# A change to a kernel

A Trainium2 kernel in Tile. Each change is traced through the code before it is run; then its result is given, and at the end why.

## The inputs

From the reference program:

~~~python
kernel_name = 'mk_adj_seq_d2_adj_512_3ed22e'
def setup_inputs(seed: int = 0):
    np.random.seed(seed)
    _w = jnp.asarray
    def _rec_inputs():
        import jax
        import jax.numpy as jnp
        _gk = jax.random.key(seed)
        x = 7.22e-05 + 1 * jax.random.normal(jax.random.fold_in(_gk, 1), (64, 256, 512), jnp.float32)
        _a = jax.random.bernoulli(jax.random.fold_in(_gk, 2), 0.03125, (64, 256, 256))
        _a = jnp.logical_or(_a, jnp.swapaxes(_a, -1, -2))
        _a = jnp.logical_or(_a, jnp.eye(256, dtype=bool))
        _af = _a.astype(jnp.float32)
        adj = _af
        return x, adj
    x, adj = _rec_inputs()
    def _L0_gnn_setup():
        import jax, jax.numpy as jnp
        import numpy as np
        BS, N, H = (8, 2048, 512)
        NEG_INF = -1000000000.0
        LEAKY_SLOPE = 0.01
        key = jax.random.key(seed)
        ks = jax.random.split(key, 8)
        feats = jax.random.normal(ks[0], (BS, N, H), dtype=jnp.float32)
        adj = jax.random.randint(ks[1], (BS, N, N), 0, 2).astype(jnp.float32)
        adj = jnp.maximum(adj, jnp.eye(N, dtype=jnp.float32)[None])
        s = 1.0 / np.sqrt(H)
        return {'feats': feats, 'adj_mat': adj, 'fc_w': jax.random.normal(ks[2], (H, H), dtype=jnp.float32) * s, 'fc_b': jax.random.normal(ks[3], (H,), dtype=jnp.float32) * s, 'q_w': jax.random.normal(ks[4], (1, H), dtype=jnp.float32) * s, 'q_b': jax.random.normal(ks[5], (1,), dtype=jnp.float32) * s, 'k_w': jax.random.normal(ks[6], (1, H), dtype=jnp.float32) * s, 'k_b': jax.random.normal(ks[7], (1,), dtype=jnp.float32) * s}
    _L0_gnn_all = _L0_gnn_setup()
    _L0_gnn_in = {k: v for k, v in _L0_gnn_all.items() if k in ('fc_w', 'fc_b', 'q_w', 'q_b', 'k_w', 'k_b', )}
    del _L0_gnn_all
    def _L1_gnn_setup():
        import jax, jax.numpy as jnp
        import numpy as np
        NUM_HEADS = 8
        EPS = 1e-09
        key = jax.random.key(seed)
        ks = jax.random.split(key, 8)
        B, N, D = (2, 2048, 512)
        s = 1.0 / np.sqrt(D)
        x = jax.random.normal(ks[0], (B, N, D), dtype=jnp.float32)
        adjacency = jax.random.uniform(ks[1], (B, N, N), dtype=jnp.float32)
        W_q = jax.random.normal(ks[2], (D, D), dtype=jnp.float32) * s
        W_k = jax.random.normal(ks[3], (D, D), dtype=jnp.float32) * s
        W_v = jax.random.normal(ks[4], (D, D), dtype=jnp.float32) * s
        b_q = jnp.zeros((D,), jnp.float32)
        b_k = jnp.zeros((D,), jnp.float32)
        b_v = jnp.zeros((D,), jnp.float32)
        w_g = jax.random.normal(ks[5], (2 * D,), dtype=jnp.float32) * (1.0 / np.sqrt(2 * D))
        b_g = jnp.zeros((), jnp.float32)
        return {'x': x, 'adjacency': adjacency, 'W_q': W_q, 'b_q': b_q, 'W_k': W_k, 'b_k': b_k, 'W_v': W_v, 'b_v': b_v, 'w_g': w_g, 'b_g': b_g}
    _L1_gnn_all = _L1_gnn_setup()
    _L1_gnn_in = {k: v for k, v in _L1_gnn_all.items() if k in ('W_q', 'b_q', 'W_k', 'b_k', 'W_v', 'b_v', 'w_g', 'b_g', )}
    del _L1_gnn_all
    return {
        "x": x,
        "adj": adj,
        "L0_gnn_fc_w": _L0_gnn_in["fc_w"],
        "L0_gnn_fc_b": _L0_gnn_in["fc_b"],
        "L0_gnn_q_w": _L0_gnn_in["q_w"],
        "L0_gnn_q_b": _L0_gnn_in["q_b"],
        "L0_gnn_k_w": _L0_gnn_in["k_w"],
        "L0_gnn_k_b": _L0_gnn_in["k_b"],
        "L1_gnn_W_q": _L1_gnn_in["W_q"],
        "L1_gnn_b_q": _L1_gnn_in["b_q"],
        "L1_gnn_W_k": _L1_gnn_in["W_k"],
        "L1_gnn_b_k": _L1_gnn_in["b_k"],
        "L1_gnn_W_v": _L1_gnn_in["W_v"],
        "L1_gnn_b_v": _L1_gnn_in["b_v"],
        "L1_gnn_w_g": _L1_gnn_in["w_g"],
        "L1_gnn_b_g": _L1_gnn_in["b_g"],
    }
~~~

## The kernel

This version passes the check below. Parts that the changes do not touch are left out, as marked.

~~~python
from contextlib import ExitStack
import concourse.bass as bass
import concourse.tile as tile
from concourse import act_sets
from concourse import mybir
from concourse.bass import ts
from concourse.masks import make_identity
from concourse._compat import with_exitstack
F32 = mybir.dt.float32
I32 = mybir.dt.int32
# ... lines 11 to 17 stand in the diff
@with_exitstack
def kernel_body(
    ctx: ExitStack,
    tc: tile.TileContext,
    x: bass.AP,
    adj: bass.AP,
# ... lines 24 to 34 left out
    b_v: bass.AP,
    w_g: bass.AP,
    b_g: bass.AP,
    out: bass.AP,
):
    nc = tc.nc
# ... lines 41 to 47 stand in the diff
    T = GP * TPG
    TOK = GP * N
    NG = NB // GP
    SCALE = 1.0 / HD**0.5
    HALF = D // 2
    xf = x.rearrange("b n d -> (b n) d")
    af = adj.rearrange("b n m -> (b n) m")
    of = out.rearrange("b n d -> (b n) d")
    const = ctx.enter_context(tc.tile_pool(name="const", bufs=1))
    both = [i for i, a in enumerate(act_sets.SETS) if a.name == "natural_log_exp_and_others"]
    nc.scalar.add_instruction(
        mybir.InstLoadActFuncSet(
            name=nc.get_next_instruction_name(), act_func_set_id=both[0], ins=[], outs=[]
        )
    )
    ident = const.tile([P, P], F32, tag="ident", name="ident")
# ... lines 64 to 76 stand in the diff
        t = pool.tile([P, NC, D], F32, tag=tag, name=tag)
        nc.scalar.dma_start(t, src.rearrange("(c p) d -> p c d", p=P))
        return t
    def transposed_weights(w, pool, psum):
        t = pool.tile([P, NC, D], F32, tag="fcT", name="fcT")
        for hc in range(NC):
            pt = psum.tile([P, 512], F32, tag="bank", name=f"pfc_{hc}")
            for oc in range(NC):
                nc.tensor.transpose(pt[:, ts(oc, P)], w[:, oc, ts(hc, P)], ident)
            nc.vector.tensor_copy(t[:, hc, :], pt)
        return t
    wk_row = const.tile([P, D], F32, tag="wk_row", name="wk_row")
# ... lines 89 to 102 stand in the diff
            )
            psc = main.enter_context(
                tc.tile_pool(name="psc", bufs=2, space=bass.MemoryType.PSUM)
            )
            def bank(name):
# ... lines 108 to 130 stand in the diff
            wq_sb = weights(W_q, "wq", wts)
# ... lines 132 to 141 stand in the diff
                for c in range(NC):
                    nc.vector.tensor_copy(w_b[:, c, :], col[:, c : c + 1].to_broadcast([P, P]))
                pw = bank(f"pw_{n}")
                for oc in range(NC):
                    nc.tensor.matmul(
                        pw, lhsT=w_b[:, oc, :], rhs=fc_nat[:, oc, :],
                        start=(oc == 0), stop=(oc == NC - 1),
                    )
                nc.vector.tensor_copy(w_row, pw)
                pk = bank(f"pk_{n}")
                for oc in range(NC):
                    nc.tensor.matmul(
                        pk[:, 0:1], lhsT=w_b[:, oc, :], rhs=fcb_col[:, oc : oc + 1],
# ... lines 155 to 160 stand in the diff
                a11, a12, a21, a22 = (block(w, f, o) for o, f in ((0, 0), (0, 1), (1, 0), (1, 1)))
                s = wts.tile([P, 3, 2, HALF], F32, tag=f"{name}_s", name=f"{name}_s")
                nc.vector.tensor_tensor(s[:, 1], a11, a21, ALU.subtract)
                nc.vector.tensor_tensor(a21, a21, a22, ALU.add)
                nc.vector.tensor_tensor(s[:, 0], a21, a11, ALU.subtract)
                nc.vector.tensor_tensor(s[:, 2], a12, s[:, 0], ALU.subtract)
                return {1: a11, 2: a12, 3: s[:, 2], 4: a22, 5: a21, 6: s[:, 0], 7: s[:, 1]}
# ... lines 168 to 178 stand in the diff
                    self.rows, self.bias = rows, bias
                def add(self, n, dst, start):
                    l, r = (self.b[n], self.a[n]) if self.rows else (self.a[n], self.b[n])
                    for m in range(2):
                        for k in range(2):
                            nc.tensor.matmul(
                                dst[:, m, :], lhsT=l[:, k, ts(m, P)], rhs=r[:, k, :],
                                start=(start and m == 0 and k == 0), stop=(m == 1 and k == 1),
                                skip_group_check=True,
                            )
                def fresh(self, n):
                    dst = bank(f"{self.name}_{n}").rearrange("p (m k) -> p m k", m=2)
                    self.add(n, dst, True)
                    return dst
                def read(self, dst, src, o):
                    if self.bias is None:
                        nc.scalar.copy(dst, src)
                        return
                    for m in range(2):
                        nc.scalar.activation(
                            dst[:, m], src[:, m], AF.Identity,
                            bias=self.bias[:, 2 * o + m : 2 * o + m + 1],
                        )
                def keep(self, src, o, n):
                    s = four.tile([P, 2, HALF], F32, tag="s", name=f"{self.name}_s{n}")
# ... lines 204 to 218 stand in the diff
                def p7(self):
                    self.r2 = self.fresh(7)
# ... lines 221 to 237 stand in the diff
                    super().__init__(name, a, b, out, True)
                    self.to, self.recip = to, r
                def keep(self, src, o, n):
                    k = n // 4
                    s = four.tile([P, 2, HALF], F32, tag="s", name=f"{self.name}_s{n}")
                    for m in range(2):
                        nc.scalar.mul(s[:, m], src[:, m], self.recip[:, TPG * k + m : TPG * k + m + 1])
                    nc.gpsimd.tensor_tensor(s, s, self.out(o, k), ALU.add)
                    return s
                def sum(self, o, k, src, s):
                    dst = self.to(o, k)
                    for m in range(2):
                        nc.vector.scalar_tensor_tensor(
# ... lines 251 to 258 stand in the diff
            a_k = blocks_of_weights(wk_sb, "wk")
            def dot_rows(src, w_row, init, dst, name):
                junk = one.tile([P, D], F32, tag="junk", name=name)
                nc.vector.tensor_tensor_reduce(
                    out=junk, in0=src, in1=w_row, scale=1.0, scalar=init,
                    op0=ALU.mult, op1=ALU.add, accum_out=dst,
                )
# ... lines 266 to 306 stand in the diff
                        nc.tensor.transpose(
# ... lines 308 to 338 stand in the diff
                    nc.vector.reciprocal(
                        recip0[:, self.g, :], pt.rearrange("p (t r) -> p t r", t=T)[:, :, 0]
# ... lines 341 to 346 stand in the diff
                            nc.tensor.matmul(
                                y[:, ts(gr, N)], lhsT=self.x[:, gr * TPG + j, ts(c, P)],
                                rhs=self.e0[:, gr, j, :],
# ... lines 350 to 404 stand in the diff
                        for pr in range(2):
                            for par in range(2):
                                rows = slice(par * HD, (par + 1) * HD)
                                nc.tensor.matmul(
                                    sc[:, par, pr, :],
                                    lhsT=self.kT[rows, 2 * hg + pr, ts(t, P)],
                                    rhs=self.qT[rows, 2 * hg + pr, ts(gr, N)],
                                    start=True,
                                    stop=True,
# ... lines 414 to 527 stand in the diff
        fc_nat = weights(fc_w, "gfc", pool)
        with tc.tile_pool(name="gwps", bufs=2, space=bass.MemoryType.PSUM) as wps:
            fcT = transposed_weights(fc_nat, pool, wps)
        with tc.For_i(0, NG, 1) as g, ExitStack() as stack:
            one = stack.enter_context(tc.tile_pool(name="gone", bufs=1))
            ps = stack.enter_context(
                tc.tile_pool(name="gps", bufs=4, space=bass.MemoryType.PSUM)
            )
            def bank(name):
                return ps.tile([P, 512], F32, tag="gbank", name=name)
# ... lines 538 to 557 left out
            def dots(src, w_row, init, name):
                dst = tile_of([T], name)
                for t in range(T):
                    junk = tile_of([D], "gjunk")
                    nc.vector.tensor_tensor_reduce(
                        out=junk, in0=src[:, t, :], in1=w_row, scale=1.0, scalar=init,
                        op0=ALU.mult, op1=ALU.add, accum_out=dst[:, t : t + 1],
                    )
                return dst
# ... lines 567 to 591 left out
                nc.vector.tensor_tensor(fpg[:, t, :], pf, w["fcb_row"], ALU.add)
# ... lines 593 to 643 left out
                nc.vector.tensor_tensor(v[:, t, :], pp, w["bv_row"], ALU.add)
            og = tile_of([T, D], "gog")
            for t in range(T):
                j0 = (t // TPG) * TPG
                for h in range(NH):
# ... lines 649 to 665 left out
                    for j in range(TPG):
                        nc.tensor.matmul(
                            o[:, 0:HD], lhsT=eT[:, ts(j, P)], rhs=v[:, j0 + j, ts(h, HD)],
                            start=(j == 0), stop=(j == TPG - 1),
                        )
                    nc.vector.scalar_tensor_tensor(
                        og[:, t, ts(h, HD)], o[:, 0:HD], s1, x1[:, t, ts(h, HD)],
                        ALU.mult, ALU.add,
# ... lines 674 to 685 stand in the diff
    "L1_gnn_W_q", "L1_gnn_b_q", "L1_gnn_W_k", "L1_gnn_b_k", "L1_gnn_W_v", "L1_gnn_b_v",
    "L1_gnn_w_g", "L1_gnn_b_g",
# ... lines 688 to 696 left out
    arrays, args = {}, []
# ... lines 698 to 703 left out
    for i, (shape, dtype) in enumerate(_OUTS):
# ... lines 705 to 711 left out
~~~

## The check

Each version is built for the chip and then run in the instruction-level simulator with its race detector on. The run must end, and the outputs must be finite and agree with the reference within bounds. A version can fail by a data race, a semaphore race, a deadlock, NaN or inf, wrong values, a read of memory that it has not written, or a refusal by the build. The simulator fills memory that was never written with NaN and refuses most reads of bytes that still belong to an earlier tile. Tile gives a tile its slot at its first write; tiles of one tag take their slots in the order in which the code first writes them, while other ready work may be reordered; a deadlock over slots is found when the kernel is built.

## Change 1, to the kernel above

~~~diff
--- before.py
+++ after.py
@@ -11,7 +11,7 @@
 AF = mybir.ActivationFunctionType
 ALU = mybir.AluOpType
 AX = mybir.AxisListType
-PE = mybir.EngineType.PE
+ENGINES = {getattr(mybir.EngineType, e) for e in ("PE", "DVE", "Activation", "Pool", "SP")}
 P = 128
 LOWEST = -3.4028234663852886e38
 R_LOW, R_HIGH = 1e-20, 1e25
@@ -41,7 +41,7 @@
     NB, N, D = x.shape
     NH = 8
     HD = D // NH
-    HA = HD + 1
+    RS = P // 4
     NC = D // P
     TPG = N // P
     GP = 2
@@ -64,13 +64,13 @@
     make_identity(nc, ident)
     eps = const.tile([P, 1], F32, tag="eps", name="eps")
     nc.gpsimd.memset(eps, 1e-9)
-    def column(src, tag):
-        t = const.tile([P, NC], F32, tag=tag, name=tag)
+    def column(src, tag, pool=const):
+        t = pool.tile([P, NC], F32, tag=tag, name=tag)
         nc.scalar.dma_start(t, src.rearrange("(c p) -> p c", p=P))
         return t
-    def row(src, tag):
+    def row(src, tag, pool=const):
         n = src.shape[0]
-        t = const.tile([P, n], F32, tag=tag, name=tag)
+        t = pool.tile([P, n], F32, tag=tag, name=tag)
         nc.scalar.dma_start(t, src.unsqueeze(0).to_broadcast([P, n]))
         return t
     def weights(src, tag, pool):
@@ -89,14 +89,13 @@
     wq_row = const.tile([P, D], F32, tag="wq_row", name="wq_row")
     kqc = const.tile([P, 2], F32, tag="kqc", name="kqc")
     recip0 = const.tile([P, NG, T], F32, tag="recip0", name="recip0")
-    recip1 = const.tile([P, NG, T, NH], F32, tag="recip1", name="recip1")
+    recip1 = const.tile([P, NG, 4, 8], F32, tag="recip1", name="recip1")
     def fast():
         main = ExitStack()
         with main:
             one = main.enter_context(tc.tile_pool(name="one", bufs=1))
             wts = main.enter_context(tc.tile_pool(name="wts", bufs=1))
             two = main.enter_context(tc.tile_pool(name="two", bufs=2))
-            three = main.enter_context(tc.tile_pool(name="three", bufs=3))
             four = main.enter_context(tc.tile_pool(name="four", bufs=4))
             ps = main.enter_context(
                 tc.tile_pool(name="ps", bufs=4, space=bass.MemoryType.PSUM)
@@ -108,23 +107,22 @@
                 return ps.tile([P, 512], F32, tag="bank", name=name)
             def pair(name):
                 return psc.tile([P, 2, 512], F32, tag="pair", name=name)
-            def load(g):
+            def load_adj(g):
+                a_sb = one.tile([P, T, N], F32, tag="adj", name=f"adj_{g}")
+                nc.sync.dma_start(a_sb, af[ts(g, TOK), :].rearrange("(t p) m -> p t m", p=P))
+                return a_sb
+            def load_x(g):
                 x_sb = one.tile([P, T, D], F32, tag="x", name=f"x_{g}")
                 nc.sync.dma_start(x_sb, xf[ts(g, TOK), :].rearrange("(t p) d -> p t d", p=P))
-                a_sb = one.tile([P, T, N], F32, tag="adj", name=f"adj_{g}")
-                nc.sync.dma_start(a_sb, af[ts(g, TOK), :].rearrange("(t p) m -> p t m", p=P))
-                return x_sb, a_sb
-            loaded = {0: load(0)}
-            v = const.tile([P, T, NH, HA], F32, tag="v", name="v")
-            nc.gpsimd.memset(v[:, :, :, HD:HA], 1.0)
-            ones = const.tile([P, P // T], F32, tag="ones", name="ones")
+                return x_sb
+            x_0, adj_0 = load_x(0), load_adj(0)
+            ones = const.tile([P, RS], F32, tag="ones", name="ones")
             nc.gpsimd.memset(ones, 1.0)
             fc_nat = one.tile([P, T, D], F32, tag="xT", name="fc_nat")
             nc.scalar.dma_start(fc_nat, fc_w.rearrange("(c p) h -> p c h", p=P))
             kw_col = column(k_w.rearrange("a h -> (a h)"), "kw_col")
             qw_col = column(q_w.rearrange("a h -> (a h)"), "qw_col")
             fcb_col = column(fc_b, "fcb_col")
-            fcb_row = row(fc_b, "fcb_row")
             qb = row(q_b, "qb")
             kb = row(k_b, "kb")
             wv_sb = weights(W_v, "wv", wts)
@@ -132,10 +130,10 @@
             wk_sb = weights(W_k, "wk", wts)
             bq_col = column(b_q, "bq_col")
             bk_col = column(b_k, "bk_col")
-            bv_row = row(b_v, "bv_row")
-            wga_row = row(w_g[0:D], "wga_row")
             wgc_row = row(w_g[D : 2 * D], "wgc_row")
-            bg = row(b_g, "bg")
+            out_row = row(b_v, "out_row")
+            fcb_row = four.tile([P, D], F32, tag="s", name="fcb_row")
+            nc.scalar.dma_start(fcb_row, fc_b.unsqueeze(0).to_broadcast([P, D]))
             fcT = transposed_weights(fc_nat, wts, ps)
             for n, (col, w_row, b) in enumerate(((kw_col, wk_row, kb), (qw_col, wq_row, qb))):
                 w_b = one.tile([P, NC, P], F32, tag="e0", name=f"w_b{n}")
@@ -155,6 +153,25 @@
                         start=(oc == 0), stop=(oc == NC - 1),
                     )
                 nc.vector.tensor_tensor(kqc[:, n : n + 1], pk[:, 0:1], b, ALU.add)
+            for wt, b in ((wq_sb, bq_col), (wk_sb, bk_col)):
+                pb = bank(f"pb_{b.name}")
+                for dc in range(NC):
+                    for c in range(NC):
+                        nc.tensor.matmul(
+                            pb[:, dc : dc + 1], lhsT=wt[:, c, ts(dc, P)], rhs=fcb_col[:, c : c + 1],
+                            start=(c == 0), stop=(c == NC - 1),
+                        )
+                nc.vector.tensor_tensor(b, pb[:, 0:NC], b, ALU.add)
+            f_b = one.tile([P, NC, P], F32, tag="e0", name="f_b")
+            for c in range(NC):
+                nc.vector.tensor_copy(f_b[:, c, :], fcb_col[:, c : c + 1].to_broadcast([P, P]))
+            pb = bank("pb_row")
+            for c in range(NC):
+                nc.tensor.matmul(
+                    pb, lhsT=f_b[:, c, :], rhs=wv_sb[:, c, :], start=(c == 0), stop=(c == NC - 1)
+                )
+            nc.vector.tensor_tensor(out_row, pb, out_row, ALU.add)
+            nc.vector.tensor_tensor(out_row, out_row, fcb_row, ALU.add)
             def block(w, r, c):
                 return w[:, 2 * r : 2 * r + 2, c * HALF : (c + 1) * HALF]
             def blocks_of_weights(w, name):
@@ -168,11 +185,10 @@
             def blocks_of_tokens(xT, name):
                 b11, b12, b21, b22 = (block(xT, f, k) for f, k in ((0, 0), (0, 1), (1, 0), (1, 1)))
                 s = one.tile([P, 4, 2, N], F32, tag="tb", name=name)
-                nc.vector.tensor_tensor(s[:, 0], b12, b11, ALU.subtract)
-                nc.vector.tensor_tensor(s[:, 1], b22, s[:, 0], ALU.subtract)
-                nc.vector.tensor_tensor(s[:, 2], b22, b12, ALU.subtract)
-                nc.vector.tensor_tensor(s[:, 3], b21, s[:, 1], ALU.subtract)
-                return {1: b11, 2: b21, 3: b22, 4: s[:, 3], 5: s[:, 0], 6: s[:, 1], 7: s[:, 2]}
+                sums = ((b12, b11), (b22, s[:, 0]), (b22, b12), (b21, s[:, 1]))
+                def issue(n):
+                    nc.vector.tensor_tensor(s[:, n], *sums[n], ALU.subtract)
+                return {1: b11, 2: b21, 3: b22, 4: s[:, 3], 5: s[:, 0], 6: s[:, 1], 7: s[:, 2]}, issue
             class Product:
                 def __init__(self, name, a, b, out, rows, bias=None):
                     self.name, self.a, self.b, self.out = name, a, b, out
@@ -204,15 +220,14 @@
                     self.read(s, src, o)
                     return s
                 def sum(self, o, k, src, s):
-                    dst = self.out(o, k)
-                    if len(dst.shape) == 4:
-                        src, s = (y.rearrange("p m (h d) -> p m h d", d=HD) for y in (src, s))
-                    nc.vector.tensor_tensor(dst, src, s, ALU.add)
+                    nc.vector.tensor_tensor(self.out(o, k), src, s, ALU.add)
                 def p1(self):
                     self.r = self.fresh(1)
                     self.s1 = self.keep(self.r, 0, 1)
                 def p2(self):
-                    self.sum(0, 0, self.fresh(2), self.s1)
+                    self.r1 = self.fresh(2)
+                def sum_00(self):
+                    self.sum(0, 0, self.r1, self.s1)
                 def p6(self):
                     self.add(6, self.r, False)
                     self.s2 = self.keep(self.r, 1, 2)
@@ -221,17 +236,14 @@
                 def p5(self):
                     self.add(5, self.r, False)
                     self.s4 = self.keep(self.r, 1, 4)
+                def sum_11(self):
                     self.sum(1, 1, self.r2, self.s4)
                 def p3(self):
                     self.add(3, self.r, False)
-                    self.last(0, 1, self.r)
-                def last(self, o, k, src):
-                    dst = self.out(o, k)
-                    if len(dst.shape) == 4:
-                        src = src.rearrange("p m (h d) -> p m h d", d=HD)
-                    self.read(dst, src, o)
+                    self.read(self.out(0, 1), self.r, 0)
                 def p4(self):
                     self.add(4, self.r2, False)
+                def sum_10(self):
                     self.sum(1, 0, self.r2, self.s2)
             class Mixed(Product):
                 def __init__(self, name, a, b, out, to, r):
@@ -251,8 +263,10 @@
                             dst[:, m], src[:, m], self.recip[:, TPG * k + m : TPG * k + m + 1],
                             s[:, m], ALU.mult, ALU.add,
                         )
-                def last(self, o, k, src):
-                    self.sum(o, k, src, self.out(o, k))
+                def p3(self):
+                    self.add(3, self.r, False)
+                def sum_01(self):
+                    self.sum(0, 1, self.r, self.out(0, 1))
             a_fc = blocks_of_weights(fcT, "fc")
             a_v = blocks_of_weights(wv_sb, "wv")
             a_q = blocks_of_weights(wq_sb, "wq")
@@ -266,41 +280,36 @@
             class Group:
                 def __init__(self, g):
                     self.g = g
-                    self.v = v
-                def dots(self):
+                    self.kq = two.tile([P, 2, T], F32, tag="kq", name=f"kq_{g}")
+                def load_adj(self):
+                    self.a = load_adj(self.g)
+                def load_x(self):
+                    self.x = load_x(self.g)
+                def dot(self, t):
+                    for n, w_row in enumerate((wk_row, wq_row)):
+                        dot_rows(
+                            self.x[:, t, :], w_row, kqc[:, n : n + 1],
+                            self.kq[:, n, t : t + 1], f"jkq_{self.g}_{n}_{t}",
+                        )
+                def adjt(self):
                     g = self.g
-                    self.x, self.a = loaded.pop(g)
-                    if g + 1 < NG:
-                        loaded[g + 1] = load(g + 1)
-                    self.kq = two.tile([P, 2, T], F32, tag="kq", name=f"kq_{g}")
-                    for n, w_row in enumerate((wk_row, wq_row)):
-                        for t in range(T):
-                            dot_rows(
-                                self.x[:, t, :], w_row, kqc[:, n : n + 1],
-                                self.kq[:, n, t : t + 1], f"jkq_{g}_{n}_{t}",
-                            )
-                    self.yT = one.tile([P, NC, TOK], F32, tag="xT", name=f"yT_{g}")
                     self.am = two.tile([P, GP, TPG, N], F32, tag="am", name=f"am_{g}")
                     self.e0 = one.tile([P, GP, TPG, N], F32, tag="e0", name=f"e0_{g}")
-                    self.x1 = two.tile([P, T, D], F32, tag="x1", name=f"x1_{g}")
-                    self.c = two.tile([P, T], F32, tag="c", name=f"c_{g}")
-                    self.qT = one.tile([P, NC, TOK], F32, tag="qT", name=f"qT_{g}")
-                    self.kT = one.tile([P, NC, TOK], F32, tag="kT", name=f"kT_{g}")
-                def adjt(self, gr):
-                    pt = bank(f"aTp_{self.g}_{gr}")
-                    for jc in range(TPG):
-                        for ic in range(TPG):
-                            nc.tensor.transpose(
-                                pt[:, jc * N + ic * P : jc * N + (ic + 1) * P],
-                                self.a[:, gr * TPG + ic, ts(jc, P)], ident,
-                            )
-                    nc.vector.tensor_scalar(
-                        self.e0[:, gr].rearrange("p j i -> p (j i)"), pt,
-                        1.0, 1e9, ALU.subtract, ALU.mult,
-                    )
-                    nc.scalar.activation(
-                        self.am[:, gr].rearrange("p j i -> p (j i)"), pt, AF.Identity, bias=eps
-                    )
+                    for gr in range(GP):
+                        pt = bank(f"aTp_{g}_{gr}")
+                        for jc in range(TPG):
+                            for ic in range(TPG):
+                                nc.tensor.transpose(
+                                    pt[:, jc * N + ic * P : jc * N + (ic + 1) * P],
+                                    self.a[:, gr * TPG + ic, ts(jc, P)], ident,
+                                )
+                        nc.vector.tensor_scalar(
+                            self.e0[:, gr].rearrange("p j i -> p (j i)"), pt,
+                            1.0, 1e9, ALU.subtract, ALU.mult,
+                        )
+                        nc.scalar.activation(
+                            self.am[:, gr].rearrange("p j i -> p (j i)"), pt, AF.Identity, bias=eps
+                        )
                 def queries(self):
                     self.qrow = bank(f"qrow_{self.g}")
                     for t in range(T):
@@ -308,31 +317,27 @@
                             self.qrow[:, ts(t, P)], self.kq[:, 1, t : t + 1].to_broadcast([P, P]),
                             ident,
                         )
-                def weights0(self):
-                    pt = self.qrow
-                    for gr in range(GP):
-                        for jc in range(TPG):
-                            t = gr * TPG + jc
-                            nc.vector.scalar_tensor_tensor(
-                                self.e0[:, gr, jc, :], pt[:, ts(gr, N)], self.kq[:, 0, t : t + 1],
-                                self.e0[:, gr, jc, :], ALU.add, ALU.add,
-                            )
-                        e = self.e0[:, gr].rearrange("p j i -> p (j i)")
-                        nc.vector.scalar_tensor_tensor(e, e, 0.01, e, ALU.mult, ALU.max)
-                        nc.scalar.activation(e, e, AF.Exp)
-                def sums0(self):
-                    self.sm0 = bank(f"sm0_{self.g}")[:, 0:P]
+                def weights(self, gr):
+                    for jc in range(TPG):
+                        t = gr * TPG + jc
+                        nc.vector.scalar_tensor_tensor(
+                            self.e0[:, gr, jc, :], self.qrow[:, ts(gr, N)],
+                            self.kq[:, 0, t : t + 1], self.e0[:, gr, jc, :], ALU.add, ALU.add,
+                        )
+                    e = self.e0[:, gr].rearrange("p j i -> p (j i)")
+                    nc.vector.scalar_tensor_tensor(e, e, 0.01, e, ALU.mult, ALU.max)
+                    nc.scalar.activation(e, e, AF.Exp)
+                def sums(self):
+                    sm = bank(f"sm0_{self.g}")[:, 0:P]
                     for jc in range(TPG):
                         for t in range(T):
                             gr, ic = divmod(t, TPG)
                             nc.tensor.matmul(
-                                self.sm0[ts(t, P // T), :], lhsT=ones,
-                                rhs=self.e0[:, gr, jc, ts(ic, P)],
-                                start=(jc == 0), stop=(jc == TPG - 1),
-                                tile_position=(0, t * (P // T)),
+                                sm[ts(t, RS), :], lhsT=ones, rhs=self.e0[:, gr, jc, ts(ic, P)],
+                                start=(jc == 0), stop=(jc == TPG - 1), tile_position=(0, t * RS),
                             )
                     self.sms = one.tile([P, P], F32, tag="sms", name=f"sms_{self.g}")
-                    nc.vector.tensor_copy(self.sms, self.sm0)
+                    nc.scalar.copy(self.sms, sm)
                 def recip(self):
                     pt = bank(f"rc_{self.g}")[:, 0:P]
                     nc.tensor.transpose(pt, self.sms, ident)
@@ -341,6 +346,17 @@
                     )
                 def mix(self, c):
                     g = self.g
+                    if c == 0:
+                        def of_tokens(src):
+                            return lambda o, k: src[
+                                :, TPG * k : TPG * (k + 1), o * HALF : (o + 1) * HALF
+                            ]
+                        self.yT = one.tile([P, NC, TOK], F32, tag="xT", name=f"yT_{g}")
+                        self.x1 = two.tile([P, T, D], F32, tag="x1", name=f"x1_{g}")
+                        b, self.ysum = blocks_of_tokens(self.yT, f"tb_{g}")
+                        self.pf = Mixed(
+                            f"pf_{g}", a_fc, b, of_tokens(self.x), of_tokens(self.x1), recip0[:, g, :]
+                        )
                     y = bank(f"y_{g}_{c}")
                     for gr in range(GP):
                         for j in range(TPG):
@@ -350,55 +366,41 @@
                                 start=(gr == 0 and j == 0), stop=(gr == GP - 1 and j == TPG - 1),
                                 skip_group_check=True,
                             )
-                    if c % 2:
-                        nc.vector.tensor_copy(self.yT[:, c, :], y)
-                    else:
-                        nc.scalar.copy(self.yT[:, c, :], y)
-                    if c == NC - 1:
-                        def of_tokens(src):
-                            return lambda o, k: src[
-                                :, TPG * k : TPG * (k + 1), o * HALF : (o + 1) * HALF
-                            ]
-                        b = blocks_of_tokens(self.yT, f"tb_{g}")
-                        self.f = Mixed(
-                            f"pf_{g}", a_fc, b, of_tokens(self.x), of_tokens(self.x1), recip0[:, g, :]
-                        )
-                        for t in range(T):
-                            nc.gpsimd.tensor_tensor(
-                                self.x[:, t, :], self.x[:, t, :], fcb_row, ALU.add
-                            )
+                    nc.scalar.copy(self.yT[:, c, :], y)
                 def x1t(self, t):
-                    if t == TPG:
-                        self.x1T = one.tile([P, NC, TOK], F32, tag="xT", name=f"x1T_{self.g}")
-                    pt = bank(f"x1Tp_{self.g}_{t}")
+                    g = self.g
+                    if not hasattr(self, "x1T"):
+                        def to(dst):
+                            return lambda o, k: block(dst, o, k)
+                        def to_v(o, k):
+                            return self.v[:, TPG * k : TPG * (k + 1), o * HALF : (o + 1) * HALF]
+                        self.x1T = one.tile([P, NC, TOK], F32, tag="xT", name=f"x1T_{g}")
+                        self.c = two.tile([P, T], F32, tag="c", name=f"c_{g}")
+                        self.qT = one.tile([P, NC, TOK], F32, tag="qT", name=f"qT_{g}")
+                        self.kT = one.tile([P, NC, TOK], F32, tag="kT", name=f"kT_{g}")
+                        self.v = one.tile([P, T, D], F32, tag="v", name=f"v_{g}")
+                        b, self.xsum = blocks_of_tokens(self.x1T, f"t1b_{g}")
+                        self.pv = Product(f"pv_{g}", a_v, b, to_v, True)
+                        self.pq = Product(f"pq_{g}", a_q, b, to(self.qT), False, bq_col)
+                        self.pk = Product(f"pk_{g}", a_k, b, to(self.kT), False, bk_col)
+                    pt = bank(f"x1Tp_{g}_{t}")
                     for c in range(NC):
                         nc.tensor.transpose(pt[:, ts(c, P)], self.x1[:, t, ts(c, P)], ident)
-                    dst = self.x1T[:, :, ts(t, P)]
-                    src = pt.rearrange("p (c k) -> p c k", c=NC)
-                    if t % 2:
-                        nc.scalar.copy(dst, src)
-                    else:
-                        nc.vector.tensor_copy(dst, src)
+                    nc.scalar.copy(
+                        self.x1T[:, :, ts(t, P)], pt.rearrange("p (c k) -> p c k", c=NC)
+                    )
+                def keys(self, t):
                     dot_rows(
                         self.x1[:, t, :], wgc_row, 0.0, self.c[:, t : t + 1], f"jc_{self.g}_{t}"
                     )
-                def projections(self):
-                    def to_v(o, k):
-                        return self.v[:, TPG * k : TPG * (k + 1), 4 * o : 4 * o + 4, 0:HD]
-                    def to(dst):
-                        return lambda o, k: block(dst, o, k)
-                    g = self.g
-                    b = blocks_of_tokens(self.x1T, f"t1b_{g}")
-                    self.pv = Product(f"pv_{g}", a_v, b, to_v, True)
-                    self.pq = Product(f"pq_{g}", a_q, b, to(self.qT), False, bq_col)
-                    self.pk = Product(f"pk_{g}", a_k, b, to(self.kT), False, bk_col)
-                    for t in range(T):
-                        nc.gpsimd.tensor_tensor(
-                            self.x1[:, t, :], self.x1[:, t, :], bv_row, ALU.add
-                        )
+                def residual(self, t):
+                    nc.gpsimd.tensor_tensor(
+                        self.x1[:, t, :], self.x1[:, t, :], out_row, ALU.add
+                    )
                 def scores(self, u):
                     g, (gr, hg) = self.g, divmod(u, 2)
-                    es = []
+                    if u == 0:
+                        self.e, self.esum, self.oTs, self.o = {}, {}, {}, {}
                     for jc in range(TPG):
                         t = gr * TPG + jc
                         sc = pair(f"sc_{g}_{u}_{jc}").rearrange("p a (b i) -> p a b i", b=2)
@@ -414,114 +416,179 @@
                                 )
                         e = four.tile([P, 2, 2, N], F32, tag="e", name=f"e_{g}_{u}_{jc}")
                         nc.scalar.activation(e, sc, AF.Exp, bias=self.c[:, t : t + 1], scale=SCALE)
-                        ef = e.rearrange("p a b i -> p (a b) i")
-                        nc.vector.tensor_tensor(
-                            ef, ef,
-                            self.am[:, gr, jc, :].unsqueeze(1).to_broadcast([P, 4, N]), ALU.mult,
-                        )
-                        es.append(e)
-                    self.es = getattr(self, "es", {})
-                    self.es[u] = es
-                def attend(self, u, ic):
+                        self.e[u, jc] = e
+                def factor(self, u, jc):
+                    ef = self.e[u, jc].rearrange("p a b i -> p (a b) i")
+                    nc.vector.tensor_tensor(
+                        ef, ef,
+                        self.am[:, u // 2, jc, :].unsqueeze(1).to_broadcast([P, 4, N]), ALU.mult,
+                    )
+                def both(self, u):
+                    self.esum[u] = two.tile([P, 2, 2, N], F32, tag="es", name=f"es_{self.g}_{u}")
+                    nc.vector.tensor_tensor(self.esum[u], self.e[u, 0], self.e[u, 1], ALU.add)
+                def attend(self, u):
                     g, (gr, hg) = self.g, divmod(u, 2)
-                    es, t = self.es[u], gr * TPG + ic
-                    o = bank(f"o_{g}_{u}_{ic}")[:, 0 : 4 * HA].rearrange("p (h d) -> p h d", d=HA)
+                    po = pair(f"oT_{g}_{u}")
+                    oT = po[:, 0, :].rearrange("p (r i) -> p r i", r=2)
+                    sm = po[:, 1, 0:N]
+                    for pr in range(2):
+                        for jc in range(TPG):
+                            for par in range(2):
+                                h = 4 * hg + 2 * pr + par
+                                nc.tensor.matmul(
+                                    oT[par * HD : (par + 1) * HD, pr, :],
+                                    lhsT=self.v[:, gr * TPG + jc, ts(h, HD)],
+                                    rhs=self.e[u, jc][:, par, pr, :],
+                                    start=(jc == 0),
+                                    stop=(jc == TPG - 1),
+                                )
                     for h in range(4):
-                        pr, par = divmod(h, 2)
-                        for jc in range(TPG):
-                            nc.tensor.matmul(
-                                o[:, h, :],
-                                lhsT=es[jc][:, par, pr, ts(ic, P)],
-                                rhs=self.v[:, gr * TPG + jc, 4 * hg + h, :],
-                                start=(jc == 0),
-                                stop=(jc == TPG - 1),
+                        nc.tensor.matmul(
+                            sm[ts(h, RS), :], lhsT=ones, rhs=self.esum[u][:, h % 2, h // 2, :],
+                            start=True, stop=True, tile_position=(0, h * RS),
+                        )
+                    self.oTs[u] = two.tile([P, 3, N], F32, tag="oTs", name=f"oTs_{g}_{u}")
+                    nc.scalar.copy(
+                        self.oTs[u].rearrange("p n i -> p (n i)"),
+                        po.rearrange("p a i -> p (a i)")[:, 0 : 3 * N],
+                    )
+                def back(self, u):
+                    self.o[u] = pair(f"o_{self.g}_{u}")
+                    for ic in range(TPG):
+                        for n in range(2):
+                            nc.tensor.transpose(
+                                self.o[u][:, 0, ts(2 * ic + n, P)], self.oTs[u][:, n, ts(ic, P)], ident
                             )
-                    rs = recip1[:, g, t, 4 * hg : 4 * hg + 4]
-                    nc.vector.reciprocal(rs, o[:, :, HD])
-                    if hg == 0:
-                        self.os = getattr(self, "os", {})
-                        self.os[t] = three.tile([P, D], F32, tag="osb", name=f"osb_{g}_{t}")
-                    osb = self.os[t]
-                    half = slice(4 * hg * HD, 4 * (hg + 1) * HD)
+                        nc.tensor.transpose(
+                            self.o[u][:, 1, ts(ic, P)], self.oTs[u][:, 2, ts(ic, P)], ident
+                        )
+                def divide(self, u):
+                    g, (gr, hg) = self.g, divmod(u, 2)
+                    rs = recip1[:, g, u]
+                    nc.vector.reciprocal(
+                        rs, self.o[u][:, 1, 0 : TPG * P].rearrange("p (n r) -> p n r", r=RS)[:, :, 0]
+                    )
+                    osb = four.tile([P, TPG, HALF], F32, tag="osb", name=f"osb_{g}_{u}")
                     nc.vector.tensor_tensor(
-                        osb[:, half].rearrange("p (h d) -> p h d", d=HD),
-                        o[:, :, 0:HD],
-                        rs.unsqueeze(2).to_broadcast([P, 4, HD]),
-                        ALU.mult,
-                    )
-                    if hg == 1:
-                        nc.gpsimd.tensor_tensor(osb, osb, self.x1[:, t, :], ALU.add)
-                        nc.sync.dma_start(of[ts(g * T + t, P), :], osb)
-            def step(a, f):
-                def A(name, *args):
-                    if a is not None:
-                        getattr(a, name)(*args)
-                def F(name, *args):
-                    if f is not None:
-                        getattr(f, name)(*args)
-                def S(which, *ps):
-                    if f is not None:
-                        for p in ps:
-                            getattr(getattr(f, which), p)()
-                F("adjt", 0), F("adjt", 1)
-                F("queries")
-                F("weights0")
-                if a is not None:
-                    a.pk.p3(), a.pk.p4()
-                A("scores", 0)
-                A("scores", 1)
-                A("attend", 0, 0), A("attend", 0, 1)
-                F("sums0")
-                F("mix", 0), F("mix", 1)
-                F("recip")
-                F("mix", 2), F("mix", 3)
-                A("scores", 2)
-                A("attend", 1, 0), A("attend", 1, 1)
-                S("f", "p1", "p2", "p6", "p7", "p5")
-                A("scores", 3)
-                S("f", "p3")
-                A("attend", 2, 0)
-                S("f", "p4")
-                A("attend", 2, 1)
-                F("x1t", 2), F("x1t", 3)
-                F("x1t", 0), F("x1t", 1)
-                F("projections")
-                A("attend", 3, 0), A("attend", 3, 1)
-                S("pv", "p1", "p2", "p6", "p7", "p5")
-                S("pq", "p1")
-                S("pv", "p3", "p4")
-                S("pq", "p2", "p6", "p7", "p5")
-                S("pk", "p1")
-                S("pq", "p3", "p4")
-                S("pk", "p2", "p6", "p7", "p5")
-            with tc.manual_schedule(engines={PE}):
-                groups = {0: Group(0)}
-                groups[0].dots()
-                step(None, groups[0])
+                        osb.rearrange("p t (h d) -> p (t h) d", d=HD),
+                        self.o[u][:, 0, :].rearrange("p (n d) -> p n d", d=HD),
+                        rs.unsqueeze(2).to_broadcast([P, TPG * 4, HD]), ALU.mult,
+                    )
+                    half = slice(hg * HALF, (hg + 1) * HALF)
+                    nc.gpsimd.tensor_tensor(
+                        osb, osb, self.x1[:, gr * TPG : (gr + 1) * TPG, half], ALU.add
+                    )
+                    nc.sync.dma_start(
+                        of[ts(GP * g + gr, N), half].rearrange("(t p) d -> p t d", p=P), osb
+                    )
+            def in_range(lo, hi, name):
+                n0, n1 = (hi - lo) * T, (hi - lo) * T * NH
+                ok = one.tile([P, n0 + n1], F32, tag="tb", name=f"ok_{name}")
+                for src, a, b in ((recip0[:, lo:hi].rearrange("p g t -> p (g t)"), 0, n0),
+                                  (recip1[:, lo:hi].rearrange("p g u n -> p (g u n)"), n0, n0 + n1)):
+                    nc.vector.tensor_scalar(ok[:, a:b], src, R_LOW, None, ALU.is_ge)
+                    nc.vector.scalar_tensor_tensor(
+                        ok[:, a:b], src, R_HIGH, ok[:, a:b], ALU.is_le, ALU.mult
+                    )
+                okp = const.tile([P, 1], F32, tag=f"okp_{name}", name=f"okp_{name}")
+                nc.vector.tensor_reduce(okp, ok, AX.X, ALU.min)
+                return okp
+            def step(a, f, n):
+                def of(group):
+                    def issue(pieces):
+                        for piece in pieces.split():
+                            name, *args = piece.split(":")
+                            if group is None:
+                                continue
+                            target = group
+                            if "." in name:
+                                part, name = name.split(".")
+                                target = getattr(group, part)
+                            getattr(target, name)(*map(int, args))
+                    return issue
+                A, F, X = of(a), of(f), of(n)
+                F("adjt")
+                X("load_adj")
+                A("pv.sum_11 scores:0")
+                F("queries weights:0")
+                A("pv.p3")
+                F("weights:1")
+                A("pv.p4 factor:0:0 factor:0:1 pv.sum_10 both:0 scores:2")
+                F("sums")
+                A("attend:0 factor:2:0 factor:2:1 both:2")
+                F("mix:0 mix:1")
+                A("back:0 divide:0")
+                F("ysum:0 recip mix:2 mix:3")
+                A("attend:2")
+                F("ysum:1 ysum:2 ysum:3")
+                F("pf.p1 pf.p2 pf.p6 pf.sum_00")
+                A("scores:1")
+                F("pf.p5 pf.p7")
+                A("factor:1:0 factor:1:1 both:1 back:2 divide:2")
+                F("pf.sum_11 pf.p3 pf.sum_01")
+                A("scores:3 factor:3:0")
+                F("pf.p4 pf.sum_10")
+                A("factor:3:1 both:3")
+                X("load_x")
+                F("x1t:2 x1t:3 x1t:0 x1t:1")
+                A("attend:1")
+                F("xsum:0 xsum:1 xsum:2 xsum:3 keys:2 keys:3 keys:0 keys:1")
+                F("pq.p1 pq.p2 pq.sum_00")
+                A("back:1 divide:1")
+                F("pq.p6 pq.p7")
+                A("attend:3")
+                F("pq.p5 pk.p1 pq.sum_11")
+                X("dot:0")
+                A("back:3 divide:3")
+                F("pq.p3 pq.p4 pq.sum_10")
+                F("residual:0 residual:1 residual:2 residual:3")
+                X("dot:1")
+                F("pk.p2 pk.p6 pk.sum_00 pk.p7 pk.p5 pk.sum_11")
+                X("dot:2")
+                F("pv.p1 pk.p3 pk.p4 pk.sum_10")
+                X("dot:3")
+                F("pv.p2 pv.p6 pv.sum_00 pv.p7 pv.p5")
+            def last_step(a):
+                def A(pieces):
+                    for piece in pieces.split():
+                        name, *args = piece.split(":")
+                        target = a
+                        if "." in name:
+                            part, name = name.split(".")
+                            target = getattr(a, part)
+                        getattr(target, name)(*map(int, args))
+                A("pv.sum_11 scores:0 pv.p3 pv.p4 factor:0:0 factor:0:1 pv.sum_10 both:0")
+                A("scores:2 attend:0 factor:2:0 factor:2:1 both:2 back:0")
+                A("scores:1 divide:0 attend:2 factor:1:0 factor:1:1 both:1 back:2")
+                A("scores:3 divide:2 attend:1 factor:3:0 factor:3:1 both:3 back:1 divide:1")
+                A("attend:3 back:3 divide:3")
+            with tc.manual_schedule(engines=ENGINES):
+                f = Group(0)
+                f.x, f.a = x_0, adj_0
+                for t in range(T):
+                    f.dot(t)
+                a = None
                 for g in range(NG):
-                    if g + 1 < NG:
-                        groups[g + 1] = Group(g + 1)
-                        groups[g + 1].dots()
-                    step(groups[g], groups.get(g + 1))
-                    del groups[g]
-            n0, n1 = NG * T, NG * T * NH
-            ok = one.tile([P, 3, n0 + n1], F32, tag="ok", name="ok")
-            for src, a, b in ((recip0.rearrange("p g t -> p (g t)"), 0, n0),
-                              (recip1.rearrange("p g t h -> p (g t h)"), n0, n0 + n1)):
-                nc.vector.tensor_scalar(ok[:, 0, a:b], src, R_LOW, None, ALU.is_ge)
-                nc.vector.tensor_scalar(ok[:, 1, a:b], src, R_HIGH, None, ALU.is_le)
-            nc.vector.tensor_tensor(ok[:, 2, :], ok[:, 0, :], ok[:, 1, :], ALU.mult)
-            okp = one.tile([P, 1], F32, tag="okp", name="okp")
-            nc.vector.tensor_reduce(okp, ok[:, 2, :], AX.X, ALU.min)
+                    n = Group(g + 1) if g + 1 < NG else None
+                    step(a, f, n)
+                    a, f = f, n
+                    if g == NG - 2:
+                        ok_0 = in_range(0, NG - 2, "0")
+                last_step(a)
+            okp = in_range(NG - 2, NG, "1")
+            nc.vector.tensor_tensor(okp, okp, ok_0, ALU.min)
             pk = bank("pok")
             nc.tensor.transpose(pk[0:1, 0:P], okp, ident)
             oks = one.tile([1, 2], F32, tag="oks", name="oks")
             nc.vector.tensor_reduce(oks[:, 0:1], pk[0:1, 0:P], AX.X, ALU.min)
             nc.vector.tensor_copy(flag, oks[:, 0:1])
-        return dict(
-            fcb_row=fcb_row, bq_col=bq_col, bk_col=bk_col, bv_row=bv_row, wga_row=wga_row, wgc_row=wgc_row, bg=bg,
+    def general(pool):
+        w = dict(
+            fcb_row=row(fc_b, "fcb_row", pool), bv_row=row(b_v, "bv_row", pool),
+            wga_row=row(w_g[0:D], "wga_row", pool), wgc_row=row(w_g[D : 2 * D], "gwgc_row", pool),
+            bg=row(b_g, "bg", pool), bq_col=column(b_q, "gbq_col", pool),
+            bk_col=column(b_k, "gbk_col", pool),
         )
-    def general(w, pool):
         w["wv_sb"] = weights(W_v, "gwv", pool)
         w["wq_sb"] = weights(W_q, "gwq", pool)
         w["wk_sb"] = weights(W_k, "gwk", pool)
@@ -674,12 +741,12 @@
                     )
             nc.sync.dma_start(of[tok, :].rearrange("(t p) d -> p t d", p=P), og)
     flag = const.tile([1, 1], I32, tag="flag", name="flag")
-    w = fast()
+    fast()
     fine = nc.values_load(flag[0:1, 0:1], min_val=0, max_val=1,
                           skip_runtime_bounds_check_because="it is a product of comparisons")
     with tc.If(fine == 0):
         with tc.tile_pool(name="gw", bufs=1) as pool:
-            general(w, pool)
+            general(pool)
 _INS = [
     "x", "adj",
     "L0_gnn_fc_w", "L0_gnn_fc_b", "L0_gnn_q_w", "L0_gnn_q_b", "L0_gnn_k_w", "L0_gnn_k_b",
~~~

### Trace

1. The diff, hunk by hunk.
 - `PE` becomes `ENGINES` (PE, DVE, Activation, Pool, SP); `HA` goes, `RS = 32` comes.
 - `column`/`row` take a pool; `recip1` becomes `[P, NG, 4, 8]`; pool `three` goes.
 - Loads are split into `load_adj` and `load_x`; `v` moves to `one`; `fcb_row` uses tag `s`; `out_row` is new.
 - New bias matmuls go into `pb` banks, and `f_b` uses tag `e0`.
 - Token sums are issued singly into tag `tb`; the `Product` and `Mixed` sums are split from their matmuls.
 - `Group` is rewritten: `factor`, `both` (tag `es`), `attend` (a pair, tag `oTs`), `back`, `divide` (tag `osb`).
 - `in_range` writes `ok_...` under tag `tb`, twice.
 - `step` is reordered, `last_step` is new, `manual_schedule(engines=ENGINES)` replaces `{PE}`, and `general(pool)` loads its own rows.

2. Biases. Is the fc bias still counted? `x1` now lacks `fcb`. `pb[:, dc]` sums `wt[:, c, ts(dc, P)]` transposed times `fcb_col[:, c]` over c = 0..3, which is fcb·W for output block dc, added to `bq_col` or `bk_col`. `out_row` becomes b_v + fcb·W_v + fcb. The value bias may leave the attention because the weights sum to one. The key term loses fcb·wgc, a constant over keys that cancels in the normalisation. The matmuls read the weights before `a_v = blocks_of_weights(wv_sb, "wv")` and its siblings overwrite `a21`. Closed. The four column groups of `pb` complete one after another, so a later start flag clears only bits of finished groups.

3. Strassen-like product, reordered p6, p5, p7 for pf. r holds P1, P1+P6, P1+P6+P5; `s2` and `s4` are kept at the second and third. `sum_11` gives P7 + s4, `p3` gives P1+P6+P5+P3, `sum_10` gives P7+P4+s2. In `Mixed`, `k = n // 4` gives token half 0, 0, 1 for n = 1, 2, 4, matching the outputs (0,0), (1,0), (1,1). Closed.

4. `attend`. `oT[par*64:(par+1)*64, pr, :]` fills bank 0 of the pair with 2 x 256 fp32 = 2 KiB. Can interleaved groups clear each other? par 0 writes quadrants 0-1 and par 1 writes quadrants 2-3; pr 1 starts after pr 0 has ended. The Trainium skill, in its PSUM page, gives the zero region as bank by written quadrants, so no open group is hit. The sums fill bank 1, columns 0:256, at rows 32h for h = 0..3, so all 128 partitions are written. The copy reads columns 0:768 of the flat pair, all written.

5. `back` and `divide`. Column block 2·ic+n of `o[:, 0]` holds heads 2n and 2n+1 for token tile ic, so the order is (ic, h, d). Bank 1 holds ic·128 + 32h + r; picking r = 0 gives 8 values in order (ic, h), matching `recip1[:, g, u]` `[P, 8]`. `osb` is `[P, 2, 256]`, viewed as 8 x 64. The DMA goes to rows of `ts(GP * g + gr, N)` and columns `half`. Each DVE instruction reads PSUM through one tensor only, and Pool reads only SBUF. Closed.

6. PSUM slots in a middle step. At its start `pv.r` and `pv.r2` of group a hold 2 of 4 `bank` slots. `adjt` takes the other two and its DVE and ACT reads free them in turn; `qrow` then fits. During pq/pk at most three product banks are live in traced order, for example `pq.r`, `pq.r2`, `pk.r`. The pairs (2 slots) are each evacuated before the third is needed. No cycle appears in a plain step.

7. SBUF slots in a middle step. `e` has 4 slots: scores 0 and 2 fill them, and scores 1 follows attend 0 and both 0. `es` and `oTs` have 2 each: both 1 follows attend 0, attend 1 follows back 0. `s` peaks at three live. `xT`: `yT` is first written at mix 0, after `pv.p3` and `pv.p4`. `tb`: `ysum:0` comes after `A("pv.p4 ...")`, and `xsum:0` after `pf.p4`. `x`: `load_x` comes after `pf.sum_10`. Closed.

8. Space, roughly: `one` 59 KiB, `wts` 56, `two` 38, `four` 32, `const` 14, about 199 KiB against about 208 KiB. This is not within 5 KiB of the limit.

9. `in_range` inside the loop. NG = 64/2 = 32. The loop runs step(a, f, n), then `a, f = f, n`, then at g = 30 calls `in_range(0, NG - 2, "0")`. Are its data complete? Steps up to g = 30 have divided groups up to 29, and range 0:30 covers 0..29. The size is 120 + 960 = 1080 elements, less than the 2048 of `tb`. The values are sound.

10. Is the slot free at that place? `ok = one.tile(..., tag="tb", ...)` has one slot, since `one` has bufs=1. Its previous holder is `t1b_30`, made in `x1t`. The step for g = 30 ends with `pv.p2 pv.p6 pv.sum_00 pv.p7 pv.p5`. Product 4 of pv is still to come: `add(4, self.r2, False)` with `rows` true reads `self.b[4]`, which is `s[:, 3]` of `t1b_30`. That call is `A("pv.p4 factor:0:0 ...")` in the step for g = 31, traced after `in_range`. So `t1b_30` cannot be released before the matmuls of `pv.p4` of group 30.

11. Can DVE go past `ok`? The first write is `nc.vector.tensor_scalar(ok[:, a:b], src, R_LOW, None, ALU.is_ge)`, traced inside `with tc.manual_schedule(engines=ENGINES)`, which names DVE. On the reading that this keeps each named engine's traced order, everything DVE does in step 31 stands behind that write, including `pv.sum_11`.

12. Can PE reach `pv.p4` without DVE? `sum_11` is `self.sum(1, 1, self.r2, self.s4)`, a DVE read of `r2`; `p4` adds into the same `r2` and must follow that read. The cycle is: ok write waits for the release of `t1b_30`, the release waits for `pv.p4`, `pv.p4` waits for `pv.sum_11`, `pv.sum_11` waits behind the ok write on DVE. A second cycle stands even earlier: `pv.r`, `pv.r2`, `aTp_31_0`, `aTp_31_1` fill the four banks, and `qrow_31` needs a DVE read of an aTp bank, also behind ok.

13. Could another slot or order break it? `tb` exists only in `one`, with one slot, and PE is in the same ordered set. The second `in_range`, after `last_step`, has no pending reader of `tb` and is harmless. The old kernel used a tag `ok` of its own, after the loop.

14. Forecast. Arithmetic, banks and indices close. The one fault is the mid-loop `ok_0` tile, which asks for the only `tb` slot while `pv.p4` of group 30 still has to read it, with DVE held in order. It does not depend on timing, so the build should find a deadlock over slots. The remaining doubt is how strictly `manual_schedule` holds DVE.

Verdict before the run: it deadlocks (chance of passing: 6 in 100).

### Result

The version deadlocked.

~~~text
DeadlockException: Deadlock detected!
Tile ok_0_15672 (needed by I-15673, InstTensorScalarPtr from kernel.py::489) is waiting for a slot of tag 'tb' of pool 'one' (bufs=1); all of that tag's slots are held by t1b_30_15441.
Tile qrow_31_15710 (needed by I-15711, InstMatmult from kernel.py::316) is waiting for a slot of tag 'bank' of pool 'ps' (bufs=4); all of that tag's slots are held by aTp_31_0_15681, aTp_31_1_15688, pv_30_1_15627, pv_30_7_15661.
If the tiles on a line above must be live at the same time, raise bufs= for their tag or give some of them another tag.
  line 774, in kernel: with _tile.TileContext(nc) as tc:
~~~

## Trying a fix

Steps 10 to 12 found it. The first line pairs `ok_0` with `t1b_30`, sole holder of `tb`; the second is step 12's bank cycle: `qrow_31` behind `aTp_31_0`, `aTp_31_1`, `pv_30_1`, `pv_30_7`. The check needs a slot already idle here: `e0`, last read by `mix`.

~~~diff
--- before.py
+++ after.py
@@ -484,5 +484,5 @@
             def in_range(lo, hi, name):
                 n0, n1 = (hi - lo) * T, (hi - lo) * T * NH
-                ok = one.tile([P, n0 + n1], F32, tag="tb", name=f"ok_{name}")
+                ok = one.tile([P, n0 + n1], F32, tag="e0", name=f"ok_{name}")
                 for src, a, b in ((recip0[:, lo:hi].rearrange("p g t -> p (g t)"), 0, n0),
                                   (recip1[:, lo:hi].rearrange("p g u n -> p (g u n)"), n0, n0 + n1)):
~~~

All reads of `e0_30` precede `ok_0`, and its last reader, the `okp` reduce, precedes the first write of `e0_31` on DVE, so neither wait closes a cycle. The 1080 elements widen the 1024-element tag by 224 bytes before padding, small beside roughly 9 KiB free. The second range has no later `e0` user. The remaining doubt is a fault in step 31, `last_step` or the numerics that the deadlock hid. Chance of passing: 86 in 100.

The patched version passed the check.

The run confirms that `tag="e0"` removes the slot deadlock and that step 31, `last_step` and the numerics hid no second fault under the check; it was not run on a chip. The patch cures the fault and keeps both range calls in place. A tag of its own, about 4.2 KiB, was another place.

## Why change 1 failed

The rule comes from the message and the stated check: a tile waits at its first write until a slot of its tag is released, and with DVE held in traced order the work behind that write waits too. Before the change `ok` had a tag of its own, was written after the loop, and only PE was in the manual schedule.

On a chip. The build stops while the instructions are being ordered, so no program exists and nothing reaches a chip.

The trace in hindsight. Steps 10 to 12 decided it, and they hold. The recount agrees: 120 + 960 = 1080 elements against 2048 in `tb`, and about 199 KiB in total. Step 11 rested on a reading of `manual_schedule`, whose code is not printed; the deadlock bears that reading out. The patched version keeps the arithmetic, bank use and issue order that steps 2 to 7 closed, and passes the check with them.

To carry over. When a tile borrows a tag whose slots are all held, list every holder's remaining uses, including those deferred to a later step of the loop. If every holder has a use that stands behind the borrower's first write in a fixed engine order, or that depends on that write or on work queued behind it, the slots deadlock.
